# A change to a kernel

A Trainium2 kernel in raw Bass. Each change is traced through the code before it is run; then its result is given, and at the end why.

## The inputs

From the reference program:

~~~python
kernel_name = 'mk_seq_postln_d1_jaxref_r8_22b9d2'
_drawn_inputs = setup_inputs
def setup_inputs(seed: int=0):
    np.random.seed(seed)
    _w = jnp.asarray
    def _L0_attn_setup():
        import jax, jax.numpy as jnp
        import numpy as np
        B, S, E, H = (8, 128, 128, 16)
        EPS = 0.001
        key = jax.random.key(seed)
        ks = jax.random.split(key, 5)
        x = jax.random.normal(ks[0], (B, S, E), dtype=jnp.float32)
        Wq = jax.random.normal(ks[1], (E, E), dtype=jnp.float32) * 0.02
        Wk = jax.random.normal(ks[2], (E, E), dtype=jnp.float32) * 0.02
        Wv = jax.random.normal(ks[3], (E, E), dtype=jnp.float32) * 0.02
        rel_table = jax.random.normal(ks[4], (2 * S - 1, H), dtype=jnp.float32) * 0.02
        gamma = jnp.ones((E,), dtype=jnp.float32)
        beta = jnp.zeros((E,), dtype=jnp.float32)
        return {'x': x, 'Wq': Wq, 'Wk': Wk, 'Wv': Wv, 'rel_table': rel_table, 'gamma': gamma, 'beta': beta}
    _L0_attn_in = _L0_attn_setup()
    def _L0_ffn_setup():
        import jax, jax.numpy as jnp
        import numpy as np
        TOP_K = 4
        key = jax.random.key(seed)
        ks = jax.random.split(key, 5)
        B, T, D = (2, 128, 128)
        P, PD = (32, 32)
        return {'x': jax.random.normal(ks[0], (B, T, D), dtype=jnp.float32), 'hasher_w': jax.random.normal(ks[1], (PD, D), dtype=jnp.float32) * 0.03, 'keys': jax.random.normal(ks[2], (P, PD), dtype=jnp.float32) * 0.1, 'values_down': jax.random.normal(ks[3], (P, D, PD), dtype=jnp.float32) * 0.01, 'values_up': jax.random.normal(ks[4], (P, PD, D), dtype=jnp.float32) * 0.01, 'scale': jnp.full((1,), 0.1, dtype=jnp.float32)}
    _L0_ffn_in = _L0_ffn_setup()
    _d = {'L0_attn_x': _L0_attn_in['x'], 'L0_attn_Wq': _L0_attn_in['Wq'], 'L0_attn_Wk': _L0_attn_in['Wk'], 'L0_attn_Wv': _L0_attn_in['Wv'], 'L0_attn_rel_table': _L0_attn_in['rel_table'], 'L0_attn_gamma': _L0_attn_in['gamma'], 'L0_attn_beta': _L0_attn_in['beta'], 'L0_ffn_hasher_w': _L0_ffn_in['hasher_w'], 'L0_ffn_keys': _L0_ffn_in['keys'], 'L0_ffn_values_down': _L0_ffn_in['values_down'], 'L0_ffn_values_up': _L0_ffn_in['values_up'], 'L0_ffn_scale': _L0_ffn_in['scale']}
    _x0 = _d['L0_attn_x']
    _d['L0_attn_x'] = jax.random.normal(jax.random.fold_in(jax.random.key(seed), 1), (4, 512, 128), dtype=_x0.dtype)
    del _x0
    return _d
def setup_inputs(seed=0):
    import zlib
    import numpy as np
    out = dict(_drawn_inputs(seed))
    spreads = {'L0_attn_gamma': (1.0, 0.2), 'L0_attn_beta': (0.0, 0.1)}
    factors = {'L0_attn_Wq': 8.0,
     'L0_attn_Wk': 8.0,
     'L0_ffn_hasher_w': 42.005,
     'L0_ffn_keys': 41.407,
     'L0_ffn_values_down': 44.173,
     'L0_ffn_values_up': 40.714}
    for name, (base, spread) in spreads.items():
        noise = np.random.default_rng([zlib.crc32(name.encode()), seed]).standard_normal(out[name].shape)
        drawn = base * np.exp(spread * noise) if base else spread * noise
        out[name] = jnp.asarray(drawn.astype(out[name].dtype))
    for name, factor in factors.items():
        out[name] = (out[name] * factor).astype(out[name].dtype)
    return out
~~~

## The kernel

This version passes the check below. Parts that the changes do not touch are left out, as marked.

~~~python
import concourse.bass as bass
from concourse import mybir
from contextlib import ExitStack
def bass_postln_attention_product_key_ffn(nc, x, w_q, w_k, w_v, rel_table, gamma, beta,
                                          hasher_w, keys, values_down, values_up, ffn_scale, out):
    F32, BF16 = mybir.dt.float32, mybir.dt.bfloat16
    ALU, ACT, AX = mybir.AluOpType, mybir.ActivationFunctionType, mybir.AxisListType
    B, S, E = x.shape
    H = rel_table.shape[1]
    D = E // H
    P = 128
    C = S // P
    J = 4
    G = H // J
    U = G * C
    NE, PD = keys.shape
    NJ = P // PD
    FJ = NE // NJ
    PAIRS, HALF_TILE = G // 2, 16
    TOPK = 4
    PARTS = 3
    TERMS = PARTS * PARTS * D
    SHIFT_ROW = 96
    SCORE_SCALE = float(E) ** -0.5
# ... lines 25 to 30 left out
    EPS_ATTENTION, EPS_LN = 1e-3, 1e-5
# ... lines 32 to 38 left out
    with ctx:
# ... lines 40 to 43 left out
        def sem(name):
            return ctx.enter_context(nc.semaphore(name))
        ident, ident_bf = sb("ident", [P, P]), sb("ident_bf", [P, P], BF16)
        minus_half, zeros = sb("minus_half", [P, C]), sb("zeros", [P, NE])
        wq_sb, wk_sb, wv_sb = sb("wq_sb", [P, E]), sb("wk_sb", [P, E]), sb("wv_sb", [P, E])
        gamma_sb, beta_sb = sb("gamma_sb", [P, E]), sb("beta_sb", [P, E])
        hasher_sb, keys_sb, keys_t = sb("hasher_sb", [PD, E]), sb("keys_sb", [NE, PD]), sb("keys_t", [PD, NE])
        sim_w = sb("sim_w", [P, NE])
        down_sb = sb("down_sb", [P, NE, PD])
        up_sb = sb("up_sb", [P, FJ, E])
        scale_sb, half_scale = sb("scale_sb", [P, 1]), sb("half_scale", [P, 1])
        rel_win = sb("rel_win", [P, NWIN // P, P])
        rel_t = sb("rel_t", [P, NWIN])
        x_sb = sb("x_sb", [P, B, C, E])
# ... lines 58 to 62 left out
        q_stack, k_stack = sb("q_stack", [P, H, S], BF16), sb("k_stack", [P, H, S], BF16)
# ... lines 64 to 67 left out
        probs = sb("probs", [P, 2, J, S])
        o_sb = sb("o_sb", [P, S])
        rsum = sb("rsum", [P, C, J, 2])
        attn = sb("attn", [P, C, E])
        bias_t = sb("bias_t", [P, 2, S])
        bias_v = sb("bias_v", [P, C, H, B, D])
        z = sb("z", [P, C, E])
        stats, mv = sb("stats", [P, C, 6]), sb("mv", [P, C, 2])
        late_stats, late_mv = sb("late_stats", [P, C, 6]), sb("late_mv", [P, C, 2])
        late_veps, late_rstd = sb("late_veps", [P, C]), sb("late_rstd", [P, C])
        veps, rstd = sb("veps", [P, C]), sb("rstd", [P, C])
        x1, x1_t = sb("x1", [P, C, E]), sb("x1_t", [P, S])
        sim, top = sb("sim", [P, C, NE]), sb("top", [P, C, 8])
        sdiff, sexp = sb("sdiff", [P, C, NE]), sb("sexp", [P, C, NE])
        above, ties, rank = sb("above", [P, C, NE]), sb("ties", [P, C, NE]), sb("rank", [P, C, NE])
        keep, mask, wexp = sb("keep", [P, C, NE]), sb("mask", [P, C, NE]), sb("wexp", [P, C, NE])
        n_above, wsum, winv, wscale = sb("n_above", [P, C]), sb("wsum", [P, C]), sb("winv", [P, C]), sb("wscale", [P, C])
        w_tok, w_res = sb("w_tok", [P, C, NE]), sb("w_res", [P, C, NE])
# ... lines 86 to 88 left out
        tanh_sb = sb("tanh_sb", [P, 3, S])
        hid = sb("hid", [P, FJ, S])
        y, y_out = sb("y", [P, C, E]), sb("y_out", [P, C, E])
        st_ps = pb("st_ps", [P, 3, S])
        sm_ps = pb("sm_ps", [P, 2, S])
        ov_ps = pb("ov_ps", [P, S])
        mi_ps = pb("mi_ps", [P, S])
        si_ps = pb("si_ps", [P, S])
        stack_dram = nc.dram_tensor("stack_dram", [B, 2, H, D * PARTS * PARTS, S], BF16, kind="Internal").ap()
# ... lines 98 to 114 left out
        scores_ready, probs_ready, pv_done = sem("scores_ready"), sem("probs_ready"), sem("pv_done")
        sm_ready, max_ready = sem("sm_ready"), sem("max_ready")
        shift_chain, shift_split = sem("shift_chain"), sem("shift_split")
        v_ready, o_copied, rsum_ready = sem("v_ready"), sem("o_copied"), sem("rsum_ready")
        xb_ready = sem("xb_ready")
        misc_ready, misc_done, hidden_made = sem("misc_ready"), sem("misc_done"), sem("hidden_made")
        side_ready, side_done = sem("side_ready"), sem("side_done")
        dve_step, pool_step, act_step = sem("dve_step"), sem("pool_step"), sem("act_step")
# ... lines 123 to 128 stand in the diff
            if t == 0 and u < C:
                return [divmod(k, C) for k in range(EARLY + u * (C + 1), EARLY + (u + 1) * (C + 1))]
            return [(u + LEAD, c) for c in range(C) if more or u + LEAD < U]
        JOBS = {0: (["up0", "up1"], ["o1"]), 1: (["up2", "up3"], []), 2: (["shift1", "up4"], ["up5"]),
                3: (["up6"], ["up7"]), 4: ([], []), 5: ([], ["x1t"]),
                6: (["shift2", "sim"], ["down0"]), 7: ([], ["down1"]), 8: ([], ["o0", "down2"]),
                9: (["shift3"], ["down3"]), 10: ([], ["wt", "down4"]), 11: (["w0"], ["down5", "w1"]),
# ... lines 136 to 141 stand in the diff
        def is_misc(n):
            return n[:2] != "up" and n not in SIDE
        def is_kept(n):
            return is_misc(n) and n[:4] != "down"
        def is_side(n):
            return n in SIDE
        FIRST, SECOND, EVERY, LAST_ONE, TAIL = ((True, False, True, False), (True, True, True, False), (True,) * 4,
                                                (True, True, False, True), (False, True, False, True))
        KINDS = [FIRST, SECOND] + [EVERY] * (B - 3) + [LAST_ONE, TAIL]
        def here(n, attention, experts, more, late):
            if n in SPREAD and not attention:
# ... lines 153 to 159 stand in the diff
            before = 0 if counted is is_side else 1
            before += sum(counted(n) for kind in KINDS[:t] for n in jobs_of(kind))
            if t == B + 1:
                return before + 1
            names = jobs_of(KINDS[t])
            return before + sum(counted(n) for n in names[:names.index(name) + 1])
        def shift_job(t, g, counted):
            if g:
# ... lines 168 to 181 stand in the diff
            return next(n for n in range(1, 5) if score_bank((k - n) % (U * J)) == score_bank(k))
        DVE_STEPS = ["astats", "amv", "bstats", "bmv", "top", "above", "ties", "n_above", "rank", "keep", "mask",
                     "wexp", "wsum", "winv", "wscale", "w"]
        LATE_STEPS = ["cstats", "cmv"]
        POOL_STEPS = ["bias", "aeps", "acentre", "apow", "ascale", "gamma", "resid", "beps", "bcentre", "bpow",
                      "bscale", "sdiff"]
        LATE_POOL = ["ceps", "ccentre", "cpow"]
        ACT_STEPS = ["tanh0", "tanh1", "sexp"] + [f"tanh{j}" for j in range(2, FJ)]
# ... lines 190 to 203 stand in the diff
            return [(st_ps[:, 0, :], st_ps[:, 2, :]), (st_ps[:, 1, :], st_ps[:, 0, :])][(g - CG) % 2]
        def split_count(b, a):
            return 2 * (b - 1) + a + 1
        def is0(t):
            return t == 0
# ... lines 209 to 216 stand in the diff
            def load_slice(t, g):
                if not is0(t):
                    sp.wait_ge(scores_ready, (t - 1) * (J * U) + J * C * (g + 1))
# ... lines 220 to 289 left out
            def store(f):
                sp.wait_ge(y_made, f + 1)
# ... lines 292 to 299 stand in the diff
                n, m = t * G + g, neg_max[:, g % 2, :]
                pool.wait_ge(max_ready, n * (J * C) + J * C)
                if not (is0(t) and g == 0):
                    pool.wait_ge(misc_ready, shift_job(t, g - 1, is_misc) if g else shift_job(t - 1, G - 1, is_misc))
# ... lines 304 to 319 left out
            def norm(f, k, eps, dst, src, centre=True):
                made, done = (late_step, late_pool) if k == "c" else (dve_step, pool_step)
                m, v, scale = (late_mv, late_veps, late_rstd) if k == "c" else (mv, veps, rstd)
                pool.wait_ge(made, dve_at(f, k + "mv"))
                apart(pool)
                nc.gpsimd.tensor_scalar(v[:], m[:, :, 1], eps, None, ALU.add).then_inc(done, 1)
                if centre:
                    nc.gpsimd.tensor_tensor(dst, src, m[:, :, 0:1].to_broadcast([P, C, E]), ALU.subtract) \
                        .then_inc(done, 1)
                pool.wait_ge(done, pool_at(f, k + "eps"))
                nc.gpsimd.tensor_tensor(scale[:], v[:], minus_half[:], ALU.pow).then_inc(done, 1)
                if centre:
                    pool.wait_ge(done, pool_at(f, k + "pow"))
                    return nc.gpsimd.tensor_tensor(dst, dst, scale[:].unsqueeze(2).to_broadcast([P, C, E]), ALU.mult)
            def weigh(f, t, j):
                pool.wait_ge(hidden_made, hidden_count(f, j))
                if t < B:
                    pool.wait_ge(side_done, job(t, f"w{j}", is_side))
                else:
                    pool.wait_ge(tail_copied, TAIL_POOL.index(j) + 1)
                nc.gpsimd.tensor_tensor(hid[:, j], hid[:, j], w_rows[:, j], ALU.mult).then_inc(weighed, 1)
            def split_weights(f):
                pool.wait_ge(dve_step, dve_at(f, "w"))
                if f:
                    pool.wait_ge(side_ready, job(f, "wt", is_side))
                    apart(pool)
                nc.gpsimd.tensor_copy(w_parts[:, :, 0, :], w_tok[:]).then_inc(w_chain, 1)
                pool.wait_ge(w_chain, f * 3 + 1)
                nc.gpsimd.tensor_sub(w_res[:], w_tok[:], w_parts[:, :, 0, :]).then_inc(w_chain, 1)
                pool.wait_ge(w_chain, f * 3 + 2)
                nc.gpsimd.tensor_copy(w_parts[:, :, 1, :], w_res[:]).then_inc(w_chain, 1)
                pool.wait_ge(w_chain, f * 3 + 3)
                nc.gpsimd.tensor_sub(w_parts[:, :, 2, :], w_res[:], w_parts[:, :, 1, :]).then_inc(w_split, 1)
# ... lines 353 to 399 left out
            def round_(t, attention, experts, more, late):
# ... lines 401 to 403 left out
                if experts and attention:
                    pool.wait_ge(misc_done, job(t, f"o{PAIRS - 1}", is_kept))
                    nc.gpsimd.tensor_tensor(z[:].rearrange("p c (h d) -> p c h d", d=D),
                                            attn[:].rearrange("p c (h d) -> p c h d", d=D),
# ... lines 408 to 418 stand in the diff
                                            ALU.mult).then_inc(pool_step, 1)
                    pool.wait_ge(pool_step, pool_at(f, "gamma"))
                    nc.gpsimd.tensor_tensor(z[:], z[:], x_sb[:, f], ALU.add).then_inc(pool_step, 1)
                    if late:
                        pool.wait_ge(side_done, job(t, f"up{FJ - 1}", is_side))
                    norm(f, "b", EPS_LN, x1[:], z[:]).then_inc(pool_step, 1)
# ... lines 425 to 430 left out
                if experts:
                    pool.wait_ge(dve_step, dve_at(f, "top"))
                    nc.gpsimd.tensor_tensor(sdiff[:], sim[:], top[:, :, 0:1].to_broadcast([P, C, NE]),
                                            ALU.subtract).then_inc(pool_step, 1)
                if attention:
                    if more:
                        fetch_values(t + 1, 1)
# ... lines 438 to 444 stand in the diff
                        fetch_values(t + 1, 2)
                        split_shift(t + 1, 0)
                    if experts:
                        for j in range(FJ // 2, FJ):
                            weigh(f, t, j)
            def late_norm(f):
# ... lines 451 to 457 stand in the diff
                return nc.scalar.activation(dst, src, ACT.Copy, scale=scale)
            def middle_parts(b):
                for a in range(2):
                    act.wait_ge(*((last_resid, a + 1) if b == B - 1 else (resid_made, 2 * b + a + 1)))
                    copy(parts[:, b, a, 1, :], resid[:, b % 2, a]).then_inc(mid_made if b else first_mid, 1)
# ... lines 463 to 534 left out
            def expert_copy(t, name):
# ... lines 536 to 547 left out
                elif name in SPREAD:
                    j = int(name[1:])
                    act.wait_ge(side_ready, job(t, name, is_side))
                    if t > 1:
                        act.wait_ge(weighed, hidden_count(f - 1, j))
                    copy(w_rows[:, j], si_ps[:]).then_inc(side_done, 1)
# ... lines 554 to 560 stand in the diff
                        if name.startswith("shift") and here(name, attention, experts, more, late):
                            shift_copy(*((t, int(name[5:])) if name != "shift0" else (t + 1, 0)))
# ... lines 563 to 565 left out
                for u in range(U):
# ... lines 567 to 575 left out
                    if u == 8 and experts:
                        act.wait_ge(pool_step, pool_at(t - 1, "sdiff"))
                        nc.scalar.activation(sexp[:], sdiff[:], ACT.Exp).then_inc(act_step, 1)
                    if attention:
# ... lines 580 to 588 stand in the diff
            def resids(b):
                for a in range(2):
# ... lines 591 to 612 left out
            def attend(t, n, in_round):
                name = f"o{n}"
                if is_side(name):
                    dve.wait_ge(side_ready, job(in_round, name, is_side))
                else:
                    dve.wait_ge(misc_ready, job(in_round, name, is_misc))
                bank, done = (si_ps, side_done) if is_side(name) else (mi_ps, misc_done)
                o = bank[:].rearrange("p (c j k w) -> p c j k w", c=C, j=J, k=2)
                nc.vector.reciprocal(rsum[:], o[:, :, :, :, D]).then_inc(rsum_ready, 1)
                dve.wait_ge(rsum_ready, t * PAIRS + n + 1)
                for k in range(2):
                    g = 2 * n + k
                    i = nc.vector.tensor_tensor(attn[:, :, g * J * D:(g + 1) * J * D].rearrange("p c (j d) -> p c j d", d=D),
# ... lines 626 to 631 stand in the diff
                into, _, done = norm_buffers(k)
                for c in chunks:
                    i = nc.vector.bn_stats(into[:, c, :], src[:, c, :])
                if c == C - 1:
                    i.then_inc(done, 1)
            def mv_of(f, k):
                of, into, done = norm_buffers(k)
                dve.wait_ge(done, dve_at(f, k + "stats"))
                apart(dve)
                for c in range(C):
                    i = nc.vector.bn_aggr(into[:, c, :], of[:, c, :])
                i.then_inc(done, 1)
            def after(f, name):
                dve.wait_ge(dve_step, dve_at(f, name))
            def step(i):
                i.then_inc(dve_step, 1)
            def flat(a):
# ... lines 649 to 692 stand in the diff
                elif at == (2, 0):
# ... lines 694 to 696 left out
                elif at == ((3, 1) if late else (4, 2)):
                    dve.wait_ge(pool_step, pool_at(f, "resid"))
                    stats_of(f, "b", z, FIRST_HALF)
                elif at == ((3, 2) if late else (4, 3)):
# ... lines 701 to 707 stand in the diff
                        i = nc.vector.max(top[:, c, :], sim[:, c, :])
                    step(i)
                elif at == (7, 1):
                    after(f, "top")
                    fourth = top[:, :, TOPK - 1:TOPK].to_broadcast([P, C, NE])
# ... lines 713 to 743 left out
                elif at == (9, 3):
# ... lines 745 to 754 stand in the diff
                nc.vector.scalar_tensor_tensor(out=flat(y), in0=flat(x1), scalar=2.0, in1=si_ps[:],
                                               op0=ALU.mult, op1=ALU.add).then_inc(side_done, 1)
            def late_stats_of(f, in_round, chunks=range(C)):
                dve.wait_ge(side_done, job(in_round, f"up{FJ - 1}", is_side))
                stats_of(f, "c", y, chunks)
            def round_(t, attention, experts, more, late):
                for u in range(U):
                    maxima = maxima_of(t, u, more) if attention else []
                    for s in range(C):
                        for pos_c in maxima[s:s + 1] if s < C - 1 else maxima[s:]:
# ... lines 765 to 770 stand in the diff
                            elif (u, s) in ((4, 1), (4, 2)):
                                late_stats_of(t - 2, t, FIRST_HALF if s == 1 else SECOND_HALF)
                            elif (u, s) == (4, 3):
                                mv_of(t - 2, "c")
# ... lines 775 to 792 stand in the diff
        @block.tensor
        def _(pe):
# ... lines 795 to 841 left out
            def values(t, u):
                n, g, kc = t * U + u, u // C, u % C
                if kc == 0:
# ... lines 845 to 873 stand in the diff
                    up(t - 2, int(name[2:]), t)
                    return
                bank, ready = (si_ps, side_ready) if is_side(name) else (mi_ps, misc_ready)
                if is_side(name):
# ... lines 878 to 894 stand in the diff
                    for c in range(C):
                        i = turn(bank[:, c * P:(c + 1) * P], o_sb[:, c * P:(c + 1) * P], ident[:])
                elif name.startswith("shift"):
                    g = int(name[5:])
# ... lines 899 to 909 stand in the diff
                    for c in range(C):
# ... lines 911 to 918 left out
                elif name in SPREAD:
                    pe.wait_ge(side_done, job(t, "wt", is_side))
                    i = spread_weights(bank[:, :], int(name[1:]))
                else:
# ... lines 923 to 929 stand in the diff
                return nc.tensor.matmul(bank, spread[:, j].rearrange("r n p -> r (n p)"), w_t[:], start=True, stop=True)
# ... lines 931 to 989 left out
            def round_(t, attention, experts, more, late):
                kind = (attention, experts, more, late)
                def jobs(half):
                    for name in half:
                        if here(name, *kind):
# ... lines 995 to 1002 stand in the diff
                            maximum_scores(t, *pos_c)
# ... lines 1004 to 1018 left out
                    score(3)
# ... lines 1020 to 1033 stand in the diff
    import numpy as np
    import concourse.bacc as bacc
# ... lines 1036 to 1042 left out
        args.append(nc.dram_tensor(name, a.shape, _mybir.dt.from_np(a.dtype), kind="ExternalInput").ap())
# ... lines 1044 to 1047 left out
~~~

## The check

Each version is built for the chip and then run in the instruction-level simulator with its race detector on. The run must end, and the outputs must be finite and agree with the reference within bounds. A version can fail by a data race, a semaphore race, a deadlock, NaN or inf, wrong values, a read of memory that it has not written, or a refusal by the build. The simulator fills memory that was never written with NaN and refuses most reads of bytes that still belong to an earlier tile.

## Change 1, to the kernel above

~~~diff
--- before.py
+++ after.py
@@ -123,6 +123,8 @@
         spread_made, w_split, w_chain = sem("spread_made"), sem("w_split"), sem("w_chain")
         tail_spread, tail_copied = sem("tail_spread"), sem("tail_copied")
         tail_made, late_step, late_pool = sem("tail_made"), sem("late_step"), sem("late_pool")
+        tail_down, tail_normed = sem("tail_down"), sem("tail_normed")
+        tail_up, tail_y, half_made = sem("tail_up"), sem("tail_y"), sem("half_made")
         weighed, tail_weighed = sem("weighed"), sem("tail_weighed")
         y_made, y_stored = sem("y_made"), sem("y_stored")
         def maxima_of(t, u, more):
@@ -136,6 +138,7 @@
                 12: (["w2"], ["down6", "w3"]), 13: (["w4"], ["down7", "w5"]), 14: (["shift0", "w6"], []),
                 15: ([], ["w7"])}
         SHORT_JOBS = {**JOBS, 5: ([], []), 6: (["x1t", "shift2"], ["sim", "down0"])}
+        TAIL_JOBS = {0: (["o1"], [f"up{j}" for j in range(FJ)]), 5: ([], ["x1t"]), 6: (["sim"], []), 11: ([], ["wt"])}
         OWN = ("shift0", "shift1", "shift2", "shift3", "o0")
         SPREAD = tuple(f"w{j}" for j in range(FJ))
         SIDE = ("x1t", "sim", "o0", "wt", f"up{FJ - 1}") + SPREAD
@@ -153,7 +156,7 @@
                 return False
             return (late if n[:2] == "up" else attention if n in OWN else experts) and (more or n != "shift0")
         def jobs_at(kind, u):
-            return (SHORT_JOBS if kind == SECOND else JOBS).get(u, ([], []))
+            return (SHORT_JOBS if kind == SECOND else TAIL_JOBS if kind == TAIL else JOBS).get(u, ([], []))
         def jobs_of(kind):
             return [n for u in range(U) for half in jobs_at(kind, u) for n in half if here(n, *kind)]
         def job(t, name, counted):
@@ -168,14 +171,17 @@
                 return job(t, f"shift{g}", counted)
             return 1 if is0(t) else job(t - 1, "shift0", counted)
         FIRST_HALF, SECOND_HALF = range(C // 2), range(C // 2, C)
-        TAIL_VECTOR = [j for j in range(FJ) if j % 3 != 2]
-        TAIL_POOL = [j for j in range(FJ) if j % 3 == 2]
+        TAIL_VECTOR, TAIL_POOL = [0, 1, 3, 4, 6, 7], [2, 5]
+        TAIL_DOWN = [0, 1, 2, 3, 7, 4, 5, 6]
+        CHUNKED = 3
         def hidden_count(f, j):
-            return f * FJ + (j + 1)
-        def down_bank(t, j):
-            return st_ps[:, j % 3, :] if t == B else mi_ps[:, :]
+            return f * FJ + (TAIL_DOWN.index(j) if f == B - 1 else j) + 1
+        def tail_down_bank(j):
+            return sm_ps[:, j // 4, :] if j % 4 == 3 else st_ps[:, j % 4, :]
+        def tail_tanh(j):
+            return probs[:, j // J, j % J, :]
         def tail_bank(j):
-            return [ov_ps[:, :], sm_ps[:, 0, :], sm_ps[:, 1, :], mi_ps[:, :]][j % 4]
+            return [ov_ps[:, :], mi_ps[:, :], sm_ps[:, 0, :], sm_ps[:, 1, :]][j % 4]
         def score_bank(k):
             return 1 if k == U * J - 1 else k % 3
         def scores_since(k):
@@ -190,14 +196,16 @@
         def dve_at(f, name):
             names = LATE_STEPS if name in LATE_STEPS else DVE_STEPS
             return f * len(names) + (names.index(name) + 1)
-        POOL_TAIL, LATE_POOL_TAIL = ["aeps", "apow", "beps", "bpow", "sdiff"], ["ceps", "cpow"]
+        POOL_TAIL, LATE_POOL_TAIL = ["aeps", "apow", "beps", "bpow"], ["ceps", "cpow"]
         def pool_at(f, name):
-            tail = f == B - 1
             if name in LATE_POOL:
-                return f * len(LATE_POOL) + ((LATE_POOL_TAIL if tail else LATE_POOL).index(name) + 1)
-            return f * len(POOL_STEPS) + ((POOL_TAIL if tail else POOL_STEPS).index(name) + 1)
+                if f < B - 2:
+                    return f * len(LATE_POOL) + (LATE_POOL.index(name) + 1)
+                return (B - 2) * len(LATE_POOL) + (f - (B - 2)) * len(LATE_POOL_TAIL) + (LATE_POOL_TAIL.index(name) + 1)
+            return f * len(POOL_STEPS) + ((POOL_TAIL if f == B - 1 else POOL_STEPS).index(name) + 1)
+        ACT_TAIL = ["tanh0", "sexp"] + [f"tanh{j}" for j in TAIL_DOWN[1:]]
         def act_at(f, name):
-            return f * len(ACT_STEPS) + (ACT_STEPS.index(name) + 1)
+            return f * len(ACT_STEPS) + ((ACT_TAIL if f == B - 1 else ACT_STEPS).index(name) + 1)
         def prep_banks(b):
             return [(st_ps[:, 0, :], st_ps[:, 1, :], st_ps[:, 2, :]), (ov_ps[:, :], mi_ps[:, :], si_ps[:, :])][b % 2]
         def bias_banks(g):
@@ -209,8 +217,10 @@
         def apart(engine):
             engine.sem_inc(waits_met, 1)
         def rounds(engine, round_):
-            for t, kind in enumerate(KINDS):
+            for t, kind in enumerate(KINDS[:-1]):
                 round_(t, *kind)
+        def half_of(rows, half):
+            return rows[half * (S // 2):(half + 1) * (S // 2)].rearrange("(c p) e -> p c e", p=P)
         block = ctx.enter_context(nc.Block())
         @block.sync
         def _(sp):
@@ -292,8 +302,11 @@
                 apart(sp)
                 sp.dma_start(out[f].rearrange("(c p) e -> p c e", p=P), y_out[:]).then_inc(y_stored, 16)
             rounds(sp, round_)
-            store(B - 1)
-            sp.wait_ge(y_stored, 16 * B + 1)
+            store(B - 2)
+            sp.wait_ge(y_made, B)
+            apart(sp)
+            sp.dma_start(half_of(out[B - 1], 0), y_out[:, 0:C // 2]).then_inc(y_stored, 16)
+            sp.wait_ge(y_stored, 16 * (B + 1) + 1)
         @block.gpsimd
         def _(pool):
             def split_shift(t, g):
@@ -408,11 +421,7 @@
                                             bias_v[:, :, :, f, :], ALU.add).then_inc(pool_step, 1)
                 if attention:
                     split_shift(t, 1)
-                if experts and not attention:
-                    norm(f, "a", EPS_ATTENTION, None, None, centre=False)
-                    norm(f, "b", EPS_LN, None, None, centre=False)
-                    late_norm(t - 2)
-                elif experts:
+                if experts:
                     norm(f, "a", EPS_ATTENTION, z[:], z[:]).then_inc(pool_step, 1)
                     pool.wait_ge(pool_step, pool_at(f, "ascale"))
                     nc.gpsimd.tensor_tensor(z[:], z[:], gamma_sb[:].unsqueeze(1).to_broadcast([P, C, E]),
@@ -438,7 +447,7 @@
                     split_shift(t, 3)
                 if experts:
                     split_weights(f)
-                    for j in range(FJ // 2) if attention else TAIL_POOL:
+                    for j in range(FJ // 2):
                         weigh(f, t, j)
                 if attention:
                     if more:
@@ -451,7 +460,20 @@
                 pool.wait_ge(y_stored, f * 16 + 1)
                 norm(f, "c", EPS_LN, y_out[:], y[:]).then_inc(y_made, 1)
             rounds(pool, round_)
-            norm(B - 1, "c", EPS_LN, None, None, centre=False)
+            f = B - 1
+            norm(f, "a", EPS_ATTENTION, None, None, centre=False)
+            norm(f, "b", EPS_LN, None, None, centre=False)
+            norm(f - 1, "c", EPS_LN, None, None, centre=False)
+            split_weights(f)
+            for j in TAIL_POOL:
+                weigh(f, B, j)
+            norm(f, "c", EPS_LN, None, None, centre=False)
+            pool.wait_ge(late_pool, pool_at(f, "cpow"))
+            pool.wait_ge(y_stored, f * 16 + 1)
+            for c in SECOND_HALF:
+                i = nc.gpsimd.tensor_scalar(y_out[:, c, :], y[:, c, :], late_mv[:, c, 0:1], late_rstd[:, c:c + 1],
+                                            ALU.subtract, ALU.mult)
+            i.then_inc(half_made, 1)
         @block.scalar
         def _(act):
             def copy(dst, src, scale=1.0):
@@ -554,7 +576,7 @@
                 else:
                     act.wait_ge(misc_ready, job(t, name, is_misc))
                     j = int(name[4:])
-                    nc.scalar.activation(tanh_sb[:, j % 3, :], down_bank(t, j), ACT.Tanh, scale=0.5).then_inc(act_step, 1)
+                    nc.scalar.activation(tanh_sb[:, j % 3, :], mi_ps[:], ACT.Tanh, scale=0.5).then_inc(act_step, 1)
             def round_(t, attention, experts, more, late):
                 def copies(half):
                     for name in half:
@@ -580,9 +602,30 @@
                         exp(t, u, J - 1)
                     copies(behind)
             rounds(act, round_)
+            def tail_gate(j):
+                act.wait_ge(tail_down, TAIL_DOWN.index(j) + 1)
+                nc.scalar.activation(tail_tanh(j), tail_down_bank(j), ACT.Tanh, scale=0.5).then_inc(act_step, 1)
+            act.wait_ge(pv_done, B * U)
+            act.wait_ge(side_ready, job(B - 1, "o0", is_side))
+            copy(o_sb[:], ov_ps[:]).then_inc(o_copied, 1)
+            expert_copy(B, "x1t")
+            tail_gate(0)
+            act.wait_ge(side_done, job(B, "sim", is_side))
+            nc.scalar.activation(sexp[:], sdiff[:], ACT.Exp).then_inc(act_step, 1)
+            tail_gate(1)
+            tail_gate(2)
+            tail_gate(3)
+            tail_gate(7)
+            tail_gate(4)
+            tail_gate(5)
+            expert_copy(B, "wt")
+            tail_gate(6)
             for n, j in enumerate(TAIL_POOL):
                 act.wait_ge(tail_spread, j + 1)
                 copy(w_rows[:, j], tail_bank(j)).then_inc(tail_copied, 1)
+            act.wait_ge(half_made, 1)
+            apart(act)
+            nc.scalar.dma_start(half_of(out[B - 1], 1), y_out[:, C // 2:]).then_inc(y_stored, 16)
         @block.vector
         def _(dve):
             nc.vector.memset(q_stack[64:P].bitcast(F32), 0.0).then_inc(rows_cleared, 1)
@@ -626,6 +669,13 @@
                                                 o[:, :, :, k, 0:D], rsum[:, :, :, k].unsqueeze(3).to_broadcast([P, C, J, D]),
                                                 ALU.mult)
                 i.then_inc(done, 1)
+            def add_bias(f, part):
+                heads = slice(part.start // D, part.stop // D)
+                dve.wait_ge(side_done if part.start == 0 else misc_done,
+                            job(f, "o0", is_side) if part.start == 0 else job(f + 1, f"o{PAIRS - 1}", is_kept))
+                nc.vector.tensor_tensor(z[:, :, part].rearrange("p c (h d) -> p c h d", d=D),
+                                        attn[:, :, part].rearrange("p c (h d) -> p c h d", d=D),
+                                        bias_v[:, :, heads, f, :], ALU.add).then_inc(tail_made, 1)
             def norm_buffers(k):
                 return (late_stats, late_mv, late_step) if k == "c" else (stats, mv, dve_step)
             def stats_of(f, k, src, chunks=range(C)):
@@ -649,44 +699,13 @@
                 return a[:].rearrange("p c n -> p (c n)")
             def hidden(t, j):
                 dve.wait_ge(act_step, act_at(t - 1, f"tanh{j}"))
-                nc.vector.scalar_tensor_tensor(out=hid[:, j], in0=tanh_sb[:, j % 3, :], scalar=1.0, in1=down_bank(t, j),
+                nc.vector.scalar_tensor_tensor(out=hid[:, j], in0=tanh_sb[:, j % 3, :], scalar=1.0, in1=mi_ps[:],
                                                op0=ALU.add, op1=ALU.mult).then_inc(hidden_made, 1)
-            def tail_norms(f):
-                def normed(k, dst, n):
-                    dve.wait_ge(pool_step, pool_at(f, k + "pow"))
-                    for c in range(C):
-                        i = nc.vector.tensor_scalar(dst[:, c, :], z[:, c, :], mv[:, c, 0:1], rstd[:, c:c + 1],
-                                                    ALU.subtract, ALU.mult)
-                    i.then_inc(tail_made, 1)
-                    dve.wait_ge(tail_made, n)
-                dve.wait_ge(misc_done, job(f + 1, f"o{PAIRS - 1}", is_kept))
-                nc.vector.tensor_tensor(z[:].rearrange("p c (h d) -> p c h d", d=D),
-                                        attn[:].rearrange("p c (h d) -> p c h d", d=D),
-                                        bias_v[:, :, :, f, :], ALU.add).then_inc(tail_made, 1)
-                dve.wait_ge(tail_made, 1)
-                stats_of(f, "a", z)
-                mv_of(f, "a")
-                normed("a", z, 2)
-                nc.vector.tensor_tensor(z[:], z[:], gamma_sb[:].unsqueeze(1).to_broadcast([P, C, E]),
-                                        ALU.mult).then_inc(tail_made, 1)
-                dve.wait_ge(tail_made, 3)
-                nc.vector.tensor_tensor(z[:], z[:], x_sb[:, f], ALU.add).then_inc(tail_made, 1)
-                dve.wait_ge(tail_made, 4)
-                stats_of(f, "b", z)
-                mv_of(f, "b")
-                late_y(f - 1, B)
-                late_stats_of(f - 1, B)
-                normed("b", x1, 5)
-                mv_of(f - 1, "c")
             def expert_steps(t, u, s, attention, late):
                 f = t - 1
                 at = (u, s)
                 if at == (1, 0):
                     attend(f, PAIRS - 1, t)
-                    if not attention:
-                        tail_norms(f)
-                elif at < (5, 0) and not attention:
-                    return
                 elif at == (1, 3):
                     dve.wait_ge(pool_step, pool_at(f, "bias"))
                     stats_of(f, "a", z, FIRST_HALF)
@@ -701,7 +720,7 @@
                     stats_of(f, "b", z, SECOND_HALF)
                 elif at == ((3, 3) if late else (5, 0)):
                     mv_of(f, "b")
-                elif at == ((7, 0) if attention and not late else (6, 3)):
+                elif at == ((6, 3) if late else (7, 0)):
                     dve.wait_ge(side_done, job(t, "sim", is_side))
                     apart(dve)
                     for c in range(C):
@@ -745,10 +764,7 @@
                     after(f, "wscale")
                     step(nc.vector.tensor_tensor(w_tok[:], wexp[:], wscale[:].unsqueeze(2).to_broadcast([P, C, NE]),
                                                  ALU.mult))
-                    if not attention:
-                        for j in range(3):
-                            hidden(t, j)
-                if s == 0 and 7 <= u < 7 + FJ and (attention or u >= 10):
+                if s == 0 and 7 <= u < 7 + FJ:
                     hidden(t, u - 7)
             def late_y(f, in_round):
                 dve.wait_ge(side_ready, job(in_round, f"up{FJ - 1}", is_side))
@@ -765,6 +781,8 @@
                             maximum(t, *pos_c)
                         if attention and (u, s) == (10, 1):
                             attend(t, 0, t)
+                            if not more:
+                                add_bias(t, slice(0, E // 2))
                         if late and attention:
                             if (u, s) == (4, 0):
                                 late_y(t - 2, t)
@@ -775,18 +793,108 @@
                         if experts:
                             expert_steps(t, u, s, attention, late)
             rounds(dve, round_)
-            f = B - 1
-            for j in TAIL_VECTOR:
-                dve.wait_ge(hidden_made, hidden_count(f, j))
+            def weigh(j):
+                dve.wait_ge(hidden_made, hidden_count(B - 1, j))
                 dve.wait_ge(tail_spread, j + 1)
                 nc.vector.tensor_tensor(hid[:, j], hid[:, j], tail_bank(j), ALU.mult).then_inc(tail_weighed, 1)
+            def tail_hidden(j):
+                dve.wait_ge(act_step, act_at(B - 1, f"tanh{j}"))
+                nc.vector.scalar_tensor_tensor(out=hid[:, j], in0=tail_tanh(j), scalar=1.0, in1=tail_down_bank(j),
+                                               op0=ALU.add, op1=ALU.mult).then_inc(hidden_made, 1)
+            f = B - 1
+            attend(f, PAIRS - 1, B)
+            add_bias(f, slice(E // 2, E))
+            dve.wait_ge(tail_made, 2)
+            stats_of(f, "a", z)
+            mv_of(f, "a")
+            dve.wait_ge(dve_step, dve_at(f, "amv"))
+            for c in range(C):
+                i = nc.vector.scalar_tensor_tensor(out=z[:, c, :], in0=z[:, c, :], scalar=mv[:, c, 0:1], in1=gamma_sb[:],
+                                                   op0=ALU.subtract, op1=ALU.mult)
+            i.then_inc(tail_made, 1)
+            dve.wait_ge(tail_made, 3)
+            dve.wait_ge(pool_step, pool_at(f, "apow"))
+            for c in range(C):
+                i = nc.vector.scalar_tensor_tensor(out=z[:, c, :], in0=z[:, c, :], scalar=rstd[:, c:c + 1],
+                                                   in1=x_sb[:, f, c, :], op0=ALU.mult, op1=ALU.add)
+            i.then_inc(tail_made, 1)
+            dve.wait_ge(tail_made, 4)
+            stats_of(f, "b", z)
+            mv_of(f, "b")
+            late_y(f - 1, B)
+            late_stats_of(f - 1, B)
+            dve.wait_ge(pool_step, pool_at(f, "bpow"))
+            for c in range(C):
+                nc.vector.tensor_scalar(x1[:, c, :], z[:, c, :], mv[:, c, 0:1], rstd[:, c:c + 1],
+                                        ALU.subtract, ALU.mult).then_inc(tail_normed, 1)
+            mv_of(f - 1, "c")
+            dve.wait_ge(side_ready, job(B, "sim", is_side))
+            found = si_ps[:, 0:C * NE].rearrange("p (c n) -> p c n", c=C)
+            for c in range(C):
+                i = nc.vector.max(top[:, c, :], found[:, c, :])
+            step(i)
+            after(f, "top")
+            fourth = top[:, :, TOPK - 1:TOPK].to_broadcast([P, C, NE])
+            step(nc.vector.tensor_tensor(above[:], found, fourth, ALU.is_gt))
+            step(nc.vector.tensor_tensor(ties[:], found, fourth, ALU.is_equal))
+            nc.vector.tensor_tensor(sdiff[:], found, top[:, :, 0:1].to_broadcast([P, C, NE]), ALU.subtract)                 .then_inc(side_done, 1)
+            after(f, "above")
+            step(nc.vector.tensor_reduce(n_above[:], above[:], AX.X, ALU.add))
+            after(f, "n_above")
+            for c in range(C):
+                i = nc.vector.tensor_tensor_scan(rank[:, c, :], ties[:, c, :], zeros[:], n_above[:, c:c + 1],
+                                                 ALU.add, ALU.add)
+            step(i)
+            after(f, "rank")
+            step(nc.vector.scalar_tensor_tensor(out=flat(keep), in0=flat(rank), scalar=float(TOPK),
+                                                in1=flat(ties), op0=ALU.is_le, op1=ALU.mult))
+            after(f, "keep")
+            step(nc.vector.tensor_tensor(mask[:], keep[:], above[:], ALU.add))
+            after(f, "mask")
+            dve.wait_ge(act_step, act_at(f, "sexp"))
+            step(nc.vector.tensor_tensor(wexp[:], sexp[:], mask[:], ALU.mult))
+            after(f, "wexp")
+            step(nc.vector.tensor_reduce(wsum[:], wexp[:], AX.X, ALU.add))
+            after(f, "wsum")
+            step(nc.vector.reciprocal(winv[:], wsum[:]))
+            after(f, "winv")
+            step(nc.vector.tensor_scalar(wscale[:], winv[:], half_scale[:, 0:1], None, ALU.mult))
+            after(f, "wscale")
+            step(nc.vector.tensor_tensor(w_tok[:], wexp[:], wscale[:].unsqueeze(2).to_broadcast([P, C, NE]), ALU.mult))
+            tail_hidden(0)
+            tail_hidden(1)
+            tail_hidden(2)
+            tail_hidden(3)
+            tail_hidden(7)
+            tail_hidden(4)
+            weigh(0)
+            tail_hidden(5)
+            weigh(1)
+            tail_hidden(6)
+            weigh(3)
+            weigh(4)
+            weigh(6)
+            weigh(7)
+            dve.wait_ge(late_pool, pool_at(f - 1, "cpow"))
+            dve.wait_ge(y_stored, (f - 1) * 16 + 1)
+            for c in range(C):
+                i = nc.vector.tensor_scalar(y_out[:, c, :], y[:, c, :], late_mv[:, c, 0:1], late_rstd[:, c:c + 1],
+                                            ALU.subtract, ALU.mult)
+            i.then_inc(y_made, 1)
             dve.wait_ge(y_made, B - 1)
-            late_y(f, B + 1)
-            late_stats_of(f, B + 1)
-            mv_of(f, "c")
+            for c in range(C):
+                dve.wait_ge(tail_up, c + 1)
+                nc.vector.scalar_tensor_tensor(out=y[:, c, :], in0=x1[:, c, :], scalar=2.0,
+                                               in1=si_ps[:, c * P:(c + 1) * P], op0=ALU.mult, op1=ALU.add).then_inc(tail_y, 1)
+                dve.wait_ge(tail_y, 2 * c + 1)
+                i = nc.vector.bn_stats(late_stats[:, c, :], y[:, c, :])
+                i.then_inc(tail_y, 1)
+                dve.wait_ge(tail_y, 2 * c + 2)
+                i = nc.vector.bn_aggr(late_mv[:, c, :], late_stats[:, c, :])
+            i.then_inc(late_step, 2)
             dve.wait_ge(late_pool, pool_at(f, "cpow"))
             dve.wait_ge(y_stored, f * 16 + 1)
-            for c in range(C):
+            for c in FIRST_HALF:
                 i = nc.vector.tensor_scalar(y_out[:, c, :], y[:, c, :], late_mv[:, c, 0:1], late_rstd[:, c:c + 1],
                                             ALU.subtract, ALU.mult)
             i.then_inc(y_made, 1)
@@ -845,29 +953,40 @@
                     pe.wait_ge(v_ready, t * G + g + 1)
                     if g % 2 == 0 and not (is0(t) and g == 0):
                         pe.wait_ge(o_copied, t * PAIRS + g // 2)
-                pe.wait_ge(probs_ready, J * n + J)
+                last = n == B * U - 1
+                if not last:
+                    pe.wait_ge(probs_ready, J * n + J)
                 for j in range(J):
+                    if last:
+                        pe.wait_ge(probs_ready, J * n + j + 1)
                     i = nc.tensor.matmul(ov_ps[j * TILE:(j + 1) * TILE, :], v_cur[:, kc, g * J + j, :],
                                          probs[:, u % 2, j, :], start=(g % 2 == 0 and kc == 0),
                                          stop=(g % 2 == 1 and kc == C - 1))
                 i.then_inc(pv_done, 1)
             def turn(dst, src, idn):
                 return nc.tensor.transpose(dst, src, idn)
+            def up_part(f, j, c):
+                return nc.tensor.matmul(si_ps[:, c * P:(c + 1) * P], hid[:, j, c * P:(c + 1) * P], up_sb[:, j, :],
+                                        start=(j == 0 and c == 0), stop=(j == FJ - 1), skip_group_check=True)
             def up(f, j, in_round):
                 if j == 0:
                     count = job(in_round, f"up{FJ - 1}", is_side) - 1
                     if count > 0:
                         pe.wait_ge(side_done, count)
-                if f == B - 1:
-                    pe.wait_ge(*((tail_weighed, TAIL_VECTOR.index(j) + 1) if j in TAIL_VECTOR else
-                                 (weighed, f * FJ + TAIL_POOL.index(j) + 1)))
-                else:
-                    pe.wait_ge(weighed, hidden_count(f, j))
+                pe.wait_ge(weighed, hidden_count(f, j))
                 for c in range(C):
-                    i = nc.tensor.matmul(si_ps[:, c * P:(c + 1) * P], hid[:, j, c * P:(c + 1) * P], up_sb[:, j, :],
-                                         start=(j == 0 and c == 0), stop=(j == FJ - 1), skip_group_check=True)
+                    i = up_part(f, j, c)
                 if j == FJ - 1:
                     i.then_inc(side_ready, 1)
+            def tail_up_ready(j):
+                if j in TAIL_VECTOR:
+                    pe.wait_ge(tail_weighed, TAIL_VECTOR.index(j) + 1)
+                else:
+                    pe.wait_ge(weighed, (B - 1) * FJ + TAIL_POOL.index(j) + 1)
+            def tail_product(j):
+                tail_up_ready(j)
+                for c in range(C):
+                    up_part(B - 1, j, c)
             def misc(t, name, kind):
                 f = t - 1
                 if name.startswith("up"):
@@ -878,17 +997,13 @@
                     count = job(t, name, is_side) - 1
                     if count > 0:
                         pe.wait_ge(side_done, count)
-                elif not (name.startswith("down") and down_bank(t, 0) is not mi_ps and t == B):
+                else:
                     count = job(t, name, is_kept)
                     pe.wait_ge(misc_done, count - 1 if is_kept(name) else count)
                     names = [n for n in jobs_of(kind) if is_misc(n)]
                     last = names[names.index(name) - 1] if names[0] != name else name
                     if last != name and last.startswith("down"):
                         pe.wait_ge(hidden_made, hidden_count(f, int(last[4:])))
-                    elif last == name and t == B:
-                        pe.wait_ge(hidden_made, hidden_count(f - 1, FJ - 1))
-                elif int(name[4:]) >= 3:
-                    pe.wait_ge(hidden_made, hidden_count(f, int(name[4:]) - 3))
                 if name.startswith("o"):
                     n = int(name[1:])
                     pe.wait_ge(o_copied, (f if n == PAIRS - 1 else t) * PAIRS + n + 1)
@@ -899,11 +1014,11 @@
                     pe.wait_ge(shift_split, (t + 1 if g == 0 else t) * G + g + 1)
                     i = turn(mi_bf[:, 0:P], shift_parts[:].rearrange("p i n -> p (i n)"), ident_bf[:])
                 elif name == "x1t":
-                    if kind[0]:
+                    if t < B:
                         pe.wait_ge(pool_step, pool_at(f, "bscale"))
-                    else:
-                        pe.wait_ge(tail_made, 5)
                     for c in range(C):
+                        if t == B:
+                            pe.wait_ge(tail_normed, c + 1)
                         i = turn(bank[:, c * P:(c + 1) * P], x1[:, c, :], ident[:])
                 elif name == "sim":
                     pe.wait_ge(side_done, job(t, "x1t", is_side))
@@ -923,7 +1038,7 @@
                     j = int(name[4:])
                     if j == 0:
                         pe.wait_ge(experts_loaded, 32)
-                    i = nc.tensor.matmul(down_bank(t, j), down_sb[:, j * NJ:(j + 1) * NJ, :], x1_t[:],
+                    i = nc.tensor.matmul(mi_ps[:], down_sb[:, j * NJ:(j + 1) * NJ, :], x1_t[:],
                                          start=True, stop=True)
                 i.then_inc(ready, 1)
             def spread_weights(bank, j):
@@ -995,8 +1110,6 @@
                             misc(t, name, kind)
                 for u in range(U):
                     before, behind = jobs_at(kind, u)
-                    if not attention and u == 0:
-                        before, behind = behind, before
                     todo = maxima_of(t, u, more) if attention else []
                     def maxima(k):
                         for pos_c in todo[k:k + 1] if k < C - 1 else todo[k:]:
@@ -1020,14 +1133,64 @@
                     maxima(3)
                     jobs(behind)
             rounds(pe, round_)
+            def keep_running(bank, n):
+                for _ in range(n):
+                    nc.tensor.matmul(bank, ident_bf[:], k_stack[:, 0, :], start=True, stop=True)
+            def tail_spreading(j):
+                spread_weights(tail_bank(j), j).then_inc(tail_spread, 1)
+            def tail_first_layer(j):
+                nc.tensor.matmul(tail_down_bank(j), down_sb[:, j * NJ:(j + 1) * NJ, :], x1_t[:],
+                                 start=True, stop=True).then_inc(tail_down, 1)
+            f = B - 1
+            values(f, U - 1)
+            pe.wait_ge(hidden_made, hidden_count(f - 1, FJ - 1))
+            pe.wait_ge(o_copied, B * PAIRS)
+            for c in range(C):
+                i = turn(mi_ps[:, c * P:(c + 1) * P], o_sb[:, c * P:(c + 1) * P], ident[:])
+            i.then_inc(misc_ready, 1)
+            for j in range(FJ):
+                up(f - 1, j, B)
+            keep_running(st_ps[:, 0, :], 8)
+            misc(B, "x1t", TAIL)
+            keep_running(st_ps[:, 0, :], 3)
+            misc(B, "sim", TAIL)
+            tail_first_layer(0)
+            tail_first_layer(1)
+            tail_first_layer(2)
+            tail_first_layer(3)
+            tail_first_layer(7)
+            keep_running(ov_ps[:, :], 20)
+            pe.wait_ge(hidden_made, hidden_count(f, 0))
+            tail_first_layer(4)
+            keep_running(ov_ps[:, :], 1)
+            pe.wait_ge(hidden_made, hidden_count(f, 1))
+            tail_first_layer(5)
+            misc(B, "wt", TAIL)
+            pe.wait_ge(hidden_made, hidden_count(f, 2))
+            tail_first_layer(6)
             pe.wait_ge(side_done, job(B, "wt", is_side))
-            for j in range(FJ):
-                if j >= 4:
-                    pe.wait_ge(*((tail_weighed, TAIL_VECTOR.index(j - 4) + 1) if j - 4 in TAIL_VECTOR else
-                                 (tail_copied, TAIL_POOL.index(j - 4) + 1)))
-                spread_weights(tail_bank(j), j).then_inc(tail_spread, 1)
-            for j in range(FJ):
-                up(B - 1, j, B + 1)
+            tail_spreading(0)
+            tail_spreading(1)
+            pe.wait_ge(hidden_made, hidden_count(f, 3))
+            tail_spreading(2)
+            pe.wait_ge(hidden_made, hidden_count(f, 7))
+            tail_spreading(3)
+            tail_product(0)
+            tail_spreading(4)
+            tail_product(1)
+            tail_spreading(5)
+            tail_product(2)
+            pe.wait_ge(tail_copied, 1)
+            tail_spreading(6)
+            tail_product(3)
+            tail_spreading(7)
+            tail_product(4)
+            for j in range(FJ - CHUNKED, FJ):
+                tail_up_ready(j)
+            for c in range(C):
+                for j in range(FJ - CHUNKED, FJ):
+                    i = up_part(f, j, c)
+                i.then_inc(tail_up, 1)
 _INS = ["L0_attn_x", "L0_attn_Wq", "L0_attn_Wk", "L0_attn_Wv", "L0_attn_rel_table", "L0_attn_gamma", "L0_attn_beta",
         "L0_ffn_hasher_w", "L0_ffn_keys", "L0_ffn_values_down", "L0_ffn_values_up", "L0_ffn_scale"]
 def kernel(**inputs):
~~~

### Trace

1. The diff, hunk by hunk.
 - New semaphores: tail_down, tail_normed, tail_up, tail_y, half_made.
 - TAIL_JOBS gives round 4 its own job list, and jobs_at uses it.
 - TAIL_VECTOR/TAIL_POOL become [0,1,3,4,6,7] and [2,5]. TAIL_DOWN gives a new order, hidden_count follows it, and tail_down_bank, tail_tanh and tail_bank choose banks in st_ps, sm_ps, ov_ps, mi_ps and slots in probs.
 - POOL_TAIL, pool_at and act_at get new tail counts.
 - rounds runs t = 0..3 only; each engine has a straight tail instead.
 - The last store is split in two: SP sends the first half, ACT the second.
 - DVE adds half the bias early, takes sim from si_ps, and ends with a loop over chunks.
 - PE values waits per j for the last step; up splits into up_part; the tail adds keep_running, interleaved spreading and a chunked end.

2. Sizes: B=4, S=512, E=128, H=16, D=8, C=4, J=4, G=4, U=16, FJ=8, PAIRS=2. PSUM is st_ps 3, sm_ps 2, ov_ps 1, mi_ps 1 and si_ps 1, each [P,512] fp32 of 2 KiB: eight banks in all. One slice is one bank.

3. Do the job counts still match? jobs_of(TAIL) is o1, up0..up7, x1t, sim, wt. Side jobs are up7, x1t, sim, wt. PE increments side_ready in that order. side_done comes from late_y, the ACT x1t copy, the DVE sdiff (`.then_inc(side_done, 1)`) and the ACT wt copy. Each PE side job waits for `count = job(...) - 1`, so the increments cannot swap. The only misc job is o1, with one misc_ready and one misc_done. Counts agree.

4. Step counters. The DVE tail makes astats, amv, bstats, bmv, top and so on up to w: sixteen, from 48. Pool makes aeps, apow, beps, bpow from 36. ACT makes tanh0, sexp, tanh1, 2, 3, 7, 4, 5, 6, which is ACT_TAIL's order. late_pool is 6 after f=0,1, then 7, 8 for f=2 and 9, 10 for f=3. late_step is 6 after f=2, and `i.then_inc(late_step, 2)` makes 8 = dve_at(3,"cmv"). The Trainium skill speaks of compute semaphores moving by 1; no printed line shows that an increment of 2 is refused, so this stays a small risk.

5. Does the tail deadlock? PE runs first layers 0,1,2,3,7, then waits hidden 0. DVE reaches tail_hidden(0) after w_tok, which needs sexp; ACT issues sexp after tanh0 and the sim side_done. All of that precedes PE's wait. tail_hidden(4) needs first layer 4, released by hidden 0. DVE then stops at weigh(0) for tail_spread 1; PE needs hidden 1, the wt copy and hidden 2, all available without weigh(0), and ACT's wt copy follows tanh5, whose first layer needs hidden 1 only. spreading(2) and (3) need hidden 3 and 7, done before weigh(0). Then product(0) needs weigh(0), spreading(4) precedes weigh(4), and spreading(6) needs tail_copied 1, which needs tail_spread 3. Pool's weigh(2) and weigh(5) need tail_copied 1 and 2. The chain runs to its end.

6. Bank reuse. First layers 4, 5, 6 reuse st_ps 0, 1, 2 after hidden 0, 1, 2. Spreading 2 and 3 reuse sm_ps after hidden 3 and 7. Spreading 4 (ov_ps) follows product(0), hence weigh(0); spreading 5 (mi_ps) follows product(1); 6 follows tail_copied 1; 7 follows product(3), hence weigh(3). keep_running on ov_ps runs after `pe.wait_ge(o_copied, B * PAIRS)`, and on st_ps after the last values has waited every probs_ready. Ordered throughout.

7. Operands of keep_running: ident_bf and k_stack[:, 0, :], all 128 rows. Are k_stack's upper rows written? The memset printed covers q_stack[64:P]; the line for k_stack is among those left out. Its result is never read, since each bank is rewritten with start=True. No verdict rests on it.

8. probs as the tanh store: ACT starts its tail with `act.wait_ge(pv_done, B * U)`, so every PE read of probs is over. hid is rewritten by tail_hidden after late_y, which waited for up7's side_ready, so PE's reads of the old hid are over.

9. z written early at round 3, (10,1): could Pool still read f=2's z? Its last read is the bcentre step into x1; x1t waits "bscale", sim follows, and DVE waited for sim at (6,3). This closes. The LN rewrite (z-mean)*gamma, then times rstd plus x, is the same arithmetic. `found` is the only PSUM operand of each of its instructions.

10. Stores. y_made goes 2 (Pool), 3 and 4 (DVE). DVE and Pool both wait y_stored 49 before writing y_out for f=3, so store 2 has landed. Neither half store can start before that, so the 49 cannot be met by them. The final wait of 81 is 5*16+1, both halves included.

11. The chunked end on PE:
 `for c in range(C): for j in range(FJ - CHUNKED, FJ): i = up_part(f, j, c)` and `i.then_inc(tail_up, 1)`.
 up_part writes si_ps[:, c*P:(c+1)*P]. Before this loop PE has passed tail_up_ready for 5, 6 and 7; inside it there is no wait. At c=0 three matmuls write columns 0..127 and tail_up becomes 1. PE goes straight to c=1, columns 128..255.

12. DVE at c=0: `dve.wait_ge(tail_up, c + 1)`, then scalar_tensor_tensor with `in1=si_ps[:, c * P:(c + 1) * P]`. With tail_up = 1 it reads columns 0..127 on all partitions. Is there anything that keeps PE's c=1 matmuls away meanwhile? PE waits on neither tail_y nor any other DVE semaphore here. The accumulation itself is sound: start only at j=0, c=0, and the other columns find clear bits. The bytes are disjoint too.

13. The bank is not disjoint. si_ps is one 2 KiB bank, and both accesses cover all four quadrants. The Trainium skill's PSUM page states that a TensorE write and a VectorE read on the same bank and quadrant collide even at disjoint columns, that hardware does not arbitrate, and that guarding must be by bank. The same holds for c=1 against c=2 and c=2 against c=3. Before the change, side_ready rose once, after all of j=7's chunks, and DVE read the bank as a whole. That handoff is gone for f=3.

14. Is the overlap likely? PE issues nine more matmuls right after the first tail_up, while DVE has usually reached its wait on tail_up. Nothing orders the pair on any schedule.

15. Weighing: counts, deadlock, reuse and stores close. What remains is the unordered si_ps access between PE's chunk c+1 writes and DVE's chunk c read, a PSUM bank conflict. The increment of 2 and the unseen k_stack rows are weaker. The forecast is a data race; the doubt is whether the detector compares banks or only bytes.

Verdict before the run: it fails with a data race (chance of passing: 36 in 100).

### Result

The version failed with a data race.

~~~text
PsumBankConflict: PSUM bank conflict (core 0): DVE READ(si_ps) and the earlier PE WRITE(si_ps) both use PSUM bank 7, partitions 0-31, and nothing orders them: the earlier instruction is PE instruction #1178 and engine DVE is only synchronized with PE instructions through #1169.
Prior Instruction I-4634 :  PE Matmult out=[dt.float32@si_ps_set+384:[[512, 128], [1, 128]]] in=[dt.float32@up_sb_set+896:[[1024, 128], [1, 128]], dt.float32@hid_set+3968:[[4096, 128], [1, 128]]] start_tensor_calc=False stop_tensor_calc=True tile_size=(128, 128) tile_position=(0, 0)  update:S[tail_up]++1
Current Instruction I-2555 : DVE TensorScalarPtr wait:S[tail_up]>=1 out=[dt.float32@y_set:[[512, 128], [1, 128]]] in=[dt.float32@x1_set:[[512, 128], [1, 128]], 2, dt.float32@si_ps_set:[[512, 128], [1, 128]]] op0=AluOpType.mult reverse0=False op1=AluOpType.add reverse1=False apply_transpose=False is_tensor_scalar_addr=False is_scalar_tensor_tensor=True is_tensor_tensor_scan=False negate_second_output=False  update:S[tail_y]++1
~~~

## Trying a fix

Steps 11 to 13 already found this fault. PE #1178 is the j=7, c=3 matmul (`si_ps+384`), nine after #1169, the end of chunk 0, which `tail_up` >= 1 covers. DVE reads chunk 0 in the same bank 7. Chunks that are handed over separately need separate banks; `st_ps` is free after hidden 4, 5 and 6.

~~~diff
--- before.py
+++ after.py
@@ -183,4 +183,6 @@
         def tail_bank(j):
             return [ov_ps[:, :], mi_ps[:, :], sm_ps[:, 0, :], sm_ps[:, 1, :]][j % 4]
+        def tail_up_bank(c):
+            return st_ps[:, c - 1, 0:P] if c else si_ps[:, 0:P]
         def score_bank(k):
             return 1 if k == U * J - 1 else k % 3
@@ -886,5 +888,5 @@
                 dve.wait_ge(tail_up, c + 1)
                 nc.vector.scalar_tensor_tensor(out=y[:, c, :], in0=x1[:, c, :], scalar=2.0,
-                                               in1=si_ps[:, c * P:(c + 1) * P], op0=ALU.mult, op1=ALU.add).then_inc(tail_y, 1)
+                                               in1=tail_up_bank(c), op0=ALU.mult, op1=ALU.add).then_inc(tail_y, 1)
                 dve.wait_ge(tail_y, 2 * c + 1)
                 i = nc.vector.bn_stats(late_stats[:, c, :], y[:, c, :])
@@ -984,8 +986,13 @@
                 else:
                     pe.wait_ge(weighed, (B - 1) * FJ + TAIL_POOL.index(j) + 1)
+            def tail_up_part(j, c):
+                if j == 0 and c:
+                    pe.wait_ge(hidden_made, hidden_count(B - 1, c + 3))
+                return nc.tensor.matmul(tail_up_bank(c), hid[:, j, c * P:(c + 1) * P], up_sb[:, j, :],
+                                        start=(j == 0), stop=(j == FJ - 1), skip_group_check=True)
             def tail_product(j):
                 tail_up_ready(j)
                 for c in range(C):
-                    up_part(B - 1, j, c)
+                    tail_up_part(j, c)
             def misc(t, name, kind):
                 f = t - 1
@@ -1190,5 +1197,5 @@
             for c in range(C):
                 for j in range(FJ - CHUNKED, FJ):
-                    i = up_part(f, j, c)
+                    i = tail_up_part(j, c)
                 i.then_inc(tail_up, 1)
 _INS = ["L0_attn_x", "L0_attn_Wq", "L0_attn_Wk", "L0_attn_Wv", "L0_attn_rel_table", "L0_attn_gamma", "L0_attn_beta",
~~~

Each output chunk now has its own bank, so DVE's read of chunk c meets no PE write of a later chunk. Each bank's first product sets start. The new waits cannot deadlock: hidden 6 needs only first layer 6 and spreads 0 and 1, all issued before product 0. The other tail banks stay ordered. The remaining risk is a fault hidden behind this one, such as the increment of 2 or the split stores; passing is likely. Chance of passing: 86 in 100.

The patched version passed the check.

The run confirms that four banks cure the conflict; the patched version was not run on a chip. The per-chunk overlap stays, but product 0 now waits for hidden 5 and 6, and `tail_spreading(4)` is issued after it. Separate banks are one cure and not the only one: a wait on PE for DVE's read before the next chunk's writes would order the pair too, at the cost of that overlap. The wait for hidden 4 repeats order that `weigh(0)` already gives. The forecast's "needs only first layer 6 and spreads 0 and 1" is false: ACT runs `expert_copy(B, "wt")` before `tail_gate(6)`; PE issues that job before product 0 too.

## Why change 1 failed

The rule that decides the case is on the Trainium skill's PSUM page: a TensorE write and a VectorE read that touch the same bank and quadrant must be ordered, whatever their columns. Before the change `late_y` waited for `side_ready`, raised once after all chunks of `up7`. By that page a chip would be harmed too whenever the two accesses overlap: PSUM_COLLISION, status 1004 and mostly wrong reads (not run).

The trace in hindsight. Step 13 decided the case, on the facts of steps 11 and 12, and step 14's count of later matmuls holds. The result settles the closing doubt: the detector compares banks, not only bytes. The increment of 2 on `late_step` also stands in the patched version, so this check does not refuse it. Step 7's `k_stack` rows rest on left-out lines, and so does the extra 1 in step 10's 49 and 81, whose source is not printed.

To carry over. When one completion signal over a PSUM tile is split into per-chunk signals so that VectorE can start early, check that TensorE's remaining chunks go to a different bank, or a different quadrant, from the one being read, or that a wait orders them against the read; disjoint columns do not separate them.
